# A change to a kernel

A Trainium2 kernel in raw Bass. Each change is traced through the code before it is run; then its result is given, and at the end why.

## The inputs

From the reference program:

~~~python
kernel_name = 'mk_gnn_ffn_d1_gnn_r8_3fff4c'
~~~

The reference program's inputs, by name, type and shape:

~~~text
x: float32 [12500, 256]
src: int32 [212500]
dst: int32 [212500]
edge_type_8: int32 [212500]
L0_gnn_weight: float32 [8, 256, 256]
L0_gnn_sl_w: float32 [256, 256]
L0_gnn_sl_b: float32 [256]
L0_ffn_W_fx: float32 [256, 512]
L0_ffn_b_fx: float32 [512]
L0_ffn_W_x: float32 [256, 512]
L0_ffn_b_x: float32 [512]
L0_ffn_W_slice: float32 [64, 64]
L0_ffn_b_slice: float32 [64]
L0_ffn_W_q: float32 [64, 64]
L0_ffn_W_k: float32 [64, 64]
L0_ffn_W_v: float32 [64, 64]
L0_ffn_W_out: float32 [512, 256]
L0_ffn_b_out: float32 [256]
L0_ffn_temperature: float32 [1, 8, 1, 1]
~~~

## The kernel

This version passes the check below. Parts that the changes do not touch are left out, as marked.

~~~python
from contextlib import ExitStack
import numpy as np
import concourse.bass as bass
from concourse import mybir
ALU = mybir.AluOpType
ACT = mybir.ActivationFunctionType
AX_X = mybir.AxisListType.X
F32 = mybir.dt.float32
BF16 = mybir.dt.bfloat16
I32 = mybir.dt.int32
U32 = mybir.dt.uint32
ENG = mybir.EngineType
P = 128
N, D, R, E = 12500, 256, 8, 212500
DH = D // P
EPS = 1e-5
TILES = -(-N // P)
NP = TILES * P
CH = 15
# ... lines 20 to 22 left out
MG = 8
MC = MG * CH
# ... lines 25 to 28 left out
TPB = TILES // PREPS
LAG = 5
# ... lines 31 to 34 left out
MW = D + 1
MP = 264
H, C, G = 8, 64, 64
HG = H * G
# ... lines 39 to 47 left out
def program(nc, x, src, dst, typ, w_rel, sl_w, sl_b, w_fx, b_fx, w_x, b_x, w_slice, b_slice,
# ... lines 49 to 55 left out
    with ExitStack() as whole:
        def sb(scope, name, shape, dt=F32):
            return scope.enter_context(nc.sbuf_tensor(name, shape, dt))
        def ps(scope, name, shape, dt=F32):
            return scope.enter_context(nc.psum_tensor(name, shape, dt))
        live = []
        def sem(name):
            live.append(nc.alloc_semaphore(name=name))
            return live[-1]
# ... lines 65 to 69 left out
        ident = sb(whole, "ident", [P, P])
        ones = sb(whole, "ones", [P, P])
# ... lines 72 to 74 left out
        with ExitStack() as graph:
# ... lines 76 to 79 left out
            with ExitStack() as scope:
                prepare(nc, scope, sb, ps, sem, passed, x, src, dst, typ, w_rel, sl_w, sl_b, table, base,
                        sums, starts, ident, ones, meta, w_sb, start_row, flag)
            release()
            with ExitStack() as scope:
                main_pass(nc, scope, sb, ps, sem, passed, table, base, sums, x1, slices, w_x, b_x, w_slice,
                          b_slice, temp, ident, ones, meta, w_sb, start_row, flag, tok, tok_sum)
            release()
        with ExitStack() as scope:
            token_stage(nc, scope, sb, ps, sem, w_fx, b_fx, w_q, w_k, w_v, w_out, ident, tok, tok_sum, mix)
        with ExitStack() as scope:
            output_pass(nc, scope, sb, ps, sem, b_out, x1, slices, out, ident, mix)
def prepare(nc, scope, sb, ps, sem, passed, x, src, dst, typ, w_rel, sl_w, sl_b, table, base, sums, starts,
            ident, ones, meta, w_sb, start_row, flag):
    x_t = sb(scope, "p_x", [P, TPB, D])
# ... lines 95 to 99 left out
    mv = sb(scope, "p_mv", [P, TPB, 2])
# ... lines 101 to 108 left out
    rows = sb(scope, "p_rows", [MC, 4, P])
# ... lines 110 to 118 left out
    first_of = sb(scope, "p_first_of", [MC, MG, CH])
# ... lines 120 to 161 left out
    def edges(a, turn, shift=0):
# ... lines 163 to 165 left out
    with nc.Block() as block:
# ... lines 167 to 209 left out
        def _(pool):
            nc.gpsimd.memset(ident[:, :], 0.0)
            nc.gpsimd.memset(first_of[:, :, :], 0.0)
            nc.gpsimd.memset(ones[:, :], 1.0).then_inc(const_ok, 1)
            pool.wait_ge(const_ok, 1)
            nc.gpsimd.affine_select(out=ident[:, :], in_=ident[:, :], compare_op=ALU.not_equal, fill=1.0,
                                    base=0, pattern=[[-1, P]], channel_multiplier=1).then_inc(masks_ok, 1)
            nc.gpsimd.affine_select(out=first_of[:, :, :], in_=first_of[:, :, :], compare_op=ALU.not_equal, fill=1.0,
                                    base=0, pattern=[[-CH, MG], [0, CH]], channel_multiplier=1).then_inc(masks_ok, 1)
            nc.gpsimd.memset(due[:, :], float(-NP)).then_inc(due_ok, 1)
            for n in range(MG):
                for k in range(TPB):
                    turns, g = divmod(k + LAG - 2, MG)
                    if g == n:
                        pool.wait_ge(due_ok, n + 1 - (n > (LAG - 3) % MG))
                        nc.gpsimd.affine_select(out=due[:, :], in_=due[:, :], compare_op=ALU.not_equal,
                                                fill=float(P * (k + 1) - turns * TPB * P), base=-n * CH,
# ... lines 227 to 229 left out
            def turn(i, first, last):
                for k in range(TPB):
# ... lines 232 to 234 left out
                    nc.gpsimd.tensor_tensor(xb[:, k, :], x_t[:, k, :], slb[:, :], ALU.add).then_inc(xb_ok, 1)
            several(pool, PREPS, turn)
        @block.vector
        def _(dve):
# ... lines 239 to 243 left out
            def convert(i, first):
# ... lines 245 to 248 left out
                nc.vector.tensor_copy(rows[:, :, :], raw[:, :, :]).then_inc(rows_ok, 1)
            def order(i, first):
# ... lines 251 to 254 left out
                nc.vector.tensor_tensor_reduce(junk[:, :], rows[:, 0, :], rows[:, 3, :], 1.0, 0.0, ALU.subtract,
                                               ALU.max, over[:, 0:1]).then_inc(bad_ok, 1)
            def window(i, first):
# ... lines 258 to 262 left out
                nc.vector.tensor_scalar(ow[:, 2:3], ow[:, 1:2], float(WIN - LOC), rows[:, 0, 0:1], ALU.add, ALU.min).then_inc(w_ok, 1)
            def half_key(i):
                nc.vector.scalar_tensor_tensor(out=key[:, 0, :], in0=rows[:, 1, :], scalar=float(LOC), in1=rows[:, 0, :],
                                               op0=ALU.mult, op1=ALU.add).then_inc(key_half, 1)
                nc.vector.tensor_scalar(key[:, 1, :], rows[:, 0, :], ow[:, 1:2], None, ALU.subtract).then_inc(planes_ok, 1)
            def offsets(i, first):
                dve.wait_ge(w_ok, i + 1)
                nc.vector.tensor_scalar(ow[:, 0:1], ow[:, 2:3], ow[:, 1:2], None, ALU.subtract).then_inc(off_ok, 1)
# ... lines 271 to 274 left out
            def full_key(i):
                dve.wait_ge(key_half, i + 1)
                nc.vector.tensor_scalar(key[:, 0, :], key[:, 0, :], ow[:, 2:3], None, ALU.subtract).then_inc(planes_ok, 1)
            def spans(i):
                for n, (start, width) in enumerate(((rows[:, 0, 0:1], LOC), (ow[:, 1:2], WIN))):
                    nc.vector.tensor_scalar(over[:, n + 1:n + 2], rows[:, 0, P - 1:P], float(N - 1), start,
                                            ALU.min, ALU.subtract).then_inc(bad_ok, 1)
                nc.vector.tensor_scalar(over[:, 3:4], due[:, :], ow[:, 1:2], None, ALU.subtract).then_inc(bad_ok, 1)
                dve.wait_ge(bad_ok, i * 9 + 4)
                nc.vector.tensor_scalar(due[:, :], due[:, :], float(TPB * P), None, ALU.add).then_inc(bad_ok, 1)
# ... lines 285 to 288 left out
                nc.vector.tensor_tensor(bad_sum[:, :], bad_sum[:, :], bad[:, :], ALU.add).then_inc(bad_added, 1)
            def turn(i, first, last):
# ... lines 291 to 298 left out
                for k in range(TPB):
# ... lines 300 to 302 left out
                    nc.vector.bn_aggr(mv[:, k, :], stats[:, k, :]).then_inc(mv_ok, 1)
                dve.wait_ge(mv_ok, n0 + TPB)
                nc.vector.tensor_scalar(var[:, :], mv[:, :, 1], EPS, None, ALU.add).then_inc(var_ok, 1)
# ... lines 306 to 313 left out
                for k in range(TPB):
# ... lines 315 to 317 left out
                    nc.vector.tensor_scalar(hn[:, k, :], x_t[:, k, :], mv[:, k, 0:1], rstd[:, k:k + 1],
                                            ALU.subtract, ALU.mult).then_inc(hn_ok, 1)
                spans(i)
                for k in range(TPB):
                    dve.wait_ge(own_ps, n0 + k + 1)
                    dve.wait_ge(xb_ok, n0 + k + 1)
                    nc.vector.tensor_tensor(own[:, k, :], p_own[:, k % 2, 0:D], xb[:, k, :], ALU.add).then_inc(own_ok, 1)
            several(dve, PREPS, turn)
            dve.wait_ge(bad_added, PREPS + 1)
            nc.vector.reduce_sum(bad_row[:, :], bad_sum[:, :], AX_X).then_inc(bad_rowed, 1)
# ... lines 328 to 348 left out
        def _(pe):
            pe.wait_ge(masks_ok, 2)
            pe.wait_ge(weights_in, 16 * (2 * DH + 1))
            for h in range(DH):
                for g in range(DH):
                    last = nc.tensor.transpose(p_own[:, h, g * P:(g + 1) * P], slw[:, g, h * P:(h + 1) * P], ident[:, :])
# ... lines 355 to 364 left out
            def turn(i, first, last):
# ... lines 366 to 368 left out
                nc.tensor.matmul(p_small[0:MC, 0:1], first_of[:, :, :].rearrange("p g c -> p (g c)"), rows[:, 0, 0:1],
                                 start=True, stop=True).then_inc(base_ps, 1)
                for k in range(TPB):
# ... lines 372 to 375 left out
                    for h in range(DH):
                        t = nc.tensor.transpose(p_hT[:, k % 2, h * P:(h + 1) * P], hn[:, k, h * P:(h + 1) * P], ident[:, :])
# ... lines 378 to 384 left out
                for n, plane in enumerate((rows[:, 2, :], key[:, 0, :], key[:, 1, :], rows[:, 0, :], rows[:, 1, :])):
                    t = nc.tensor.transpose(p_cols[:, n // 4, (n % 4) * P:(n % 4) * P + MC], plane, ident[0:MC, 0:MC])
                t.then_inc(cols_ps, 1)
            several(pe, PREPS, turn)
            pe.wait_ge(bad_rowed, 1)
# ... lines 390 to 401 stand in the diff
    zeros = sb(scope, "a_zeros", [P, DH * R * WIN])
    ones_bf = sb(scope, "a_ones_bf", [P, 1], BF16)
    p_chunk = ps(scope, "ap_chunk", [P, CR, 512])
    p_acc = ps(scope, "ap_acc", [P, 2, 512])
    p_tok = ps(scope, "sp_tok", [P, 4, D])
    p_lg = ps(scope, "sp_lg", [P, HG])
    p_x = ps(scope, "sp_x", [P, 512])
    p_sum = p_x[:, D:D + 4]
    wx = sb(scope, "s_wx", [P, DH, HG])
    wxT = sb(scope, "s_wxT", [C, H, P])
    ws = sb(scope, "s_ws", [C, G])
    bxT = sb(scope, "s_bxT", [C, H])
    bsl = sb(scope, "s_bsl", [1, G])
    brow = sb(scope, "s_brow", [1, HG])
    bfull = sb(scope, "s_bfull", [P, HG])
    wxs = sb(scope, "s_wxs", [P, DH, HG])
    tmp = sb(scope, "s_tmp", [P, H])
    rtmp = sb(scope, "s_rtmp", [P, H])
    real = sb(scope, "s_real", [P, TILES])
    m = sb(scope, "s_m", [P, MW])
    bs = sb(scope, "s_bs", [P, D])
    deg = sb(scope, "s_deg", [P, 2])
    xs = sb(scope, "s_xs", [P, D])
# ... lines 425 to 434 stand in the diff
    sw = sb(scope, "s_sw", [P, HG])
    one_idx = sb(scope, "g_idx", [P, 1], U32)
    row_idx = sb(scope, "g_row_idx", [P, 1], U32)
    dt = sb(scope, "g_dt", [P, 2])
    mask = sb(scope, "g_mask", [P, R])
# ... lines 440 to 446 left out
    msg = sb(scope, "g_msg", [P, MW])
    wide = sb(scope, "g_wide", [P, MP])
    consts = sem("a_consts")
    idx_ok = sem("a_idx_ok")
    kd_ok = sem("a_kd_ok")
# ... lines 452 to 457 stand in the diff
    res_ok = sem("a_res_ok")
    accumulated = sem("a_accumulated")
    g_idx_ok = sem("g_idx_ok")
    g_rows_in = sem("g_rows_in")
    g_dt_ok = sem("g_dt_ok")
# ... lines 463 to 478 left out
    tmp_ok = sem("s_tmp_ok")
# ... lines 480 to 487 left out
    var_ok = sem("s_var_ok")
    std_ok = sem("s_std_ok")
    rstd_ok = sem("s_rstd_ok")
    xn_ok = sem("s_xn_ok")
    xT_ps = sem("s_xT_ps")
# ... lines 493 to 499 stand in the diff
    sw_out = sem("s_sw_out")
    tok_ps = sem("s_tok_ps")
    sum_ok = sem("s_sum_ok")
    tok_ok = sem("s_tok_ok")
    def row(a):
        return a.rearrange("(a n) -> a n", a=1)
    def heads(a):
        return a.rearrange("p (h g) -> p h g", h=H)
# ... lines 508 to 514 stand in the diff
        sp.dma_start(m[:, :], sums[bass.ds(t * P, P), 0:MW]).then_inc(m_in, 16)
        sp.dma_start(bs[:, :], base[bass.ds(t * P, P), :]).then_inc(m_in, 16)
    def store_x1(sp, t):
        sp.wait_ge(xs_ok, t + 1)
        sp.dma_start(x1[bass.ds(t * P, P), :], xs[:, :]).then_inc(x1_out, 16)
# ... lines 520 to 526 stand in the diff
        if n == 1:
            dve.wait_ge(deg_ok, t * 2 + 1)
            nc.vector.reciprocal(deg[:, 1:2], deg[:, 0:1]).then_inc(deg_ok, 1)
        if n == 2:
            behind(dve, x1_out, t * 16)
            dve.wait_ge(deg_ok, t * 2 + 2)
            nc.vector.scalar_tensor_tensor(out=xs[:, :], in0=m[:, 0:D], scalar=deg[:, 1:2], in1=bs[:, :],
                                           op0=ALU.mult, op1=ALU.add).then_inc(xs_ok, 1)
        if n == 3:
            dve.wait_ge(xs_ok, t + 1)
            nc.vector.bn_stats(stats[:, :], xs[:, :]).then_inc(stats_ok, 1)
        if n == 4:
            dve.wait_ge(stats_ok, t + 1)
            dve.sem_inc(passed, 1)
            nc.vector.bn_aggr(mv[:, :], stats[:, :]).then_inc(mv_ok, 1)
# ... lines 542 to 584 stand in the diff
        nc.scalar.activation(dev[:, 1:2], dev[:, 0:1], ACT.Sqrt).then_inc(std_ok, 1)
    def copy_xT(act, t):
# ... lines 587 to 635 stand in the diff
        nc.gpsimd.memset(wide[:, :], 0.0).then_inc(consts, 1)
        nc.gpsimd.memset(below[:, :], 1.0).then_inc(consts, 1)
        pool.wait_ge(consts, 6)
        nc.gpsimd.affine_select(out=below[:, :], in_=below[:, :], compare_op=ALU.is_gt, fill=0.0, base=0,
                                pattern=[[-1, P]], channel_multiplier=1).then_inc(consts, 1)
        def turn(j, first, last):
            pool.wait_ge(g_idx_ok, j + 1)
            pool.sem_inc(passed, 1)
            pool.indirect_dma_start(out=rows[:, 0, 0, :], out_offset=None, in_=table,
# ... lines 645 to 649 left out
            pool.indirect_dma_start(out=sums, out_offset=bass.IndirectOffsetOnAxis(ap=row_idx[:, 0:1], axis=0),
                                    in_=wide[:, :], in_offset=None, compute_op=ALU.add).then_inc(g_scattered, 16)
# ... lines 652 to 654 left out
    def general_act(act):
        def turn(j, first, last):
# ... lines 657 to 663 left out
            nc.scalar.activation(gT[:, :, :], p_chunk[:, 1, 0:D].rearrange("p (h n) -> p h n", h=DH), ACT.Copy).then_inc(g_gT_ok, 1)
# ... lines 665 to 667 left out
            nc.scalar.activation(wide[:, 0:MW], p_lg[:, 0:MW], ACT.Copy).then_inc(g_wide_ok, 1)
        act.wait_ge(consts, 7)
        several(act, CHUNKS, turn)
        several(act, TILES, lambda t, first, last: tile_act_all(act, t))
    def general_dve(dve):
        dve.wait_ge(consts, 7)
        nc.vector.memset(msg[:, D:MW], 1.0).then_inc(g_before_ok, 1)
        def turn(j, first, last):
# ... lines 676 to 683 left out
            nc.vector.tensor_scalar(mask[:, :], count[:, 0:R], dt[:, 1:2], None, ALU.is_equal).then_inc(g_mask_ok, 1)
            if not first:
                dve.wait_ge(g_dst_ps, j)
            nc.vector.tensor_scalar(diag[:, :], ident[:, :], dt[:, 0:1], None, ALU.mult).then_inc(g_diag_ok, 1)
# ... lines 688 to 690 left out
            nc.vector.tensor_scalar(same[:, :], p_chunk[:, 0, 0:P], dt[:, 0:1], None, ALU.is_equal).then_inc(g_same_ok, 1)
            dve.wait_ge(g_same_ok, j + 1)
            dve.wait_ge(g_before_ok, j + 1)
            nc.vector.tensor_tensor_reduce(spill[:, :], same[:, :], below[:, :], 1.0, 0.0, ALU.mult, ALU.add,
# ... lines 695 to 697 left out
            nc.vector.tensor_tensor(pick[:, 2:3], dt[:, 0:1], trash[:, :], ALU.subtract).then_inc(g_pick_ok, 1)
            dve.wait_ge(g_pick_ok, j * 3 + 2)
            nc.vector.tensor_tensor(pick[:, 3:4], pick[:, 2:3], pick[:, 1:2], ALU.mult).then_inc(g_pick_ok, 1)
# ... lines 701 to 703 left out
            nc.vector.tensor_tensor(row_idx[:, :], pick[:, 3:4], trash[:, :], ALU.add).then_inc(g_row_idx_ok, 1)
            dve.wait_ge(g_mask_ok, j + 1)
            for r in range(R):
                dve.wait_ge(g_part_ps, j * R + r + 1)
                if r == 0:
                    if not first:
                        dve.wait_ge(g_comb_ps, j)
                    nc.vector.tensor_scalar(msg[:, 0:D], p_acc[:, 0, 0:D], mask[:, 0:1], None, ALU.mult).then_inc(g_msg_ok, 1)
                    continue
                dve.wait_ge(g_msg_ok, j * R + r)
                nc.vector.scalar_tensor_tensor(out=msg[:, 0:D], in0=p_acc[:, r % 2, 0:D], scalar=mask[:, r:r + 1],
                                               in1=msg[:, 0:D], op0=ALU.mult, op1=ALU.add).then_inc(g_msg_ok, 1)
        several(dve, CHUNKS, turn)
        several(dve, TILES, lambda t, first, last: tile_dve_all(dve, t))
    def general_pe(pe):
        pe.wait_ge(consts, 7)
        def turn(j, first, last):
# ... lines 721 to 723 left out
            nc.tensor.matmul(p_chunk[:, 0, 0:P], ones[:, :], diag[:, :], start=True, stop=True).then_inc(g_dst_ps, 1)
# ... lines 725 to 727 left out
            for h in range(DH):
                t = nc.tensor.transpose(p_chunk[:, 1, h * P:(h + 1) * P], rows[:, 0, 0, h * P:(h + 1) * P], ident[:, :])
            t.then_inc(g_turned, 1)
            pe.wait_ge(g_gT_ok, j + 1)
            for r in range(R):
                if not first or r >= 2:
                    pe.wait_ge(g_msg_ok, j * R + r - 1)
                for h in range(DH):
                    m = nc.tensor.matmul(p_acc[:, r % 2, 0:D], gT[:, h, :], w_sb[:, h, r, :], start=(h == 0), stop=(h == DH - 1))
# ... lines 737 to 740 left out
            nc.tensor.matmul(p_lg[:, 0:MW], same[:, :], msg[:, :], start=True, stop=True).then_inc(g_comb_ps, 1)
        several(pe, CHUNKS, turn)
        several(pe, TILES, lambda t, first, last: tile_pe_all(pe, t))
    def general_sp(sp):
        sp.wait_ge(g_scattered, CHUNKS * 16)
        load_tile(sp, 0)
        def turn(t, first, last):
            store_x1(sp, t)
            if not last:
                load_tile(sp, t + 1)
            store_slices(sp, t)
        several(sp, TILES, turn)
    with nc.Block() as block:
        @block.sync
        def _(sp):
# ... lines 756 to 758 left out
            for h in range(H):
                sp.dma_start(bxT[:, h:h + 1], b_x[h * C:(h + 1) * C].rearrange("(c a) -> c a", a=1)).then_inc(w_in, 16)
            sp.dma_start(bsl[:, :], row(b_slice)).then_inc(w_in, 16)
            sp.dma_start(tmp[:, :], temp.rearrange("a h b c -> (a b c) h").to_broadcast((P, H))).then_inc(w_in, 16)
            general = sp.value_load(flag[0:1, 0:1], min_val=0, max_val=1)
            with sp.If(general == 0):
                def load_behind(t, step):
                    sp.wait_ge(accumulated, (step - 2) * 16)
                    load_tile(sp, t)
# ... lines 768 to 781 stand in the diff
                        load_behind(t + 1, min(t + 1 - (TILES - LAG + 1) + GROUPS, GROUPS + 2))
                    store_slices(sp, t)
            with sp.Else():
                general_sp(sp)
            sp.wait_ge(x1_out, TILES * 16)
            sp.wait_ge(sw_out, TILES * 16)
        @block.gpsimd
        def _(pool):
            nc.gpsimd.iota(count[:, :], pattern=[[1, P]], base=0, channel_multiplier=0,
                           allow_small_or_imprecise_dtypes=True).then_inc(consts, 1)
            nc.gpsimd.memset(zeros[:, :], 0.0).then_inc(consts, 1)
            nc.gpsimd.memset(ones_bf[:, :], 1.0).then_inc(consts, 1)
            nc.gpsimd.memset(real[:, :], 1.0).then_inc(real_ok, 1)
            pool.wait_ge(real_ok, 1)
            nc.gpsimd.affine_select(out=real[:, :], in_=real[:, :], compare_op=ALU.is_gt, fill=0.0, base=N,
                                    pattern=[[-P, TILES]], channel_multiplier=-1).then_inc(real_ok, 1)
            general = pool.value_load(flag[0:1, 0:1], min_val=0, max_val=1)
            with pool.If(general == 0):
                def accumulate(g, b):
                    start = pool.value_load(start_row[0:1, 1, bass.ds(g * CH, 1)], min_val=0, max_val=NP)
                    pool.wait_ge(res_ok, g + 1)
                    pool.sem_inc(passed, 1)
                    pool.dma_start(sums[bass.ds(start, WIN), 0:MW], res[:, b, :], accum_op=ALU.add).then_inc(accumulated, 16)
                def turn(i, first, last):
                    for place in range(MG):
                        b = place % 2
                        g = i * MG + place
                        pool.wait_ge(idx_ok, g + 1)
                        pool.sem_inc(passed, 1)
                        for c in range(CH):
                            if not (first and place < 2):
                                pool.wait_ge(summed, (g - 2) * CH + c + 1)
# ... lines 814 to 816 left out
                                if c == CH - 1:
                                    pool.wait_ge(accumulated, (g - 1) * 16)
                                    pool.sem_inc(passed, 1)
                            pool.indirect_dma_start(
                                out=rows[:, b, c, :], out_offset=None, in_=table,
# ... lines 822 to 830 left out
        def _(act):
            act.wait_ge(consts, 3)
            general = act.value_load(flag[0:1, 0:1], min_val=0, max_val=1)
            with act.If(general == 0):
                def lists(g, b):
                    nc.scalar.activation(idx[:, b, :], meta[:, 0, bass.ds(g * CH, CH)], ACT.Copy).then_inc(idx_ok, 1)
                    nc.scalar.activation(kd[:, b, :, :], meta[:, 1:3, bass.ds(g * CH, CH)], ACT.Copy).then_inc(kd_ok, 1)
                def clear(g, b):
                    nc.scalar.activation(acc[:, b, :, :].rearrange("p a n -> p (a n)"), zeros[:, :], ACT.Copy).then_inc(acc_zero, 1)
                def collect(g, b, early):
                    if not early:
                        act.wait_ge(accumulated, (g - 1) * 16)
                    act.wait_ge(msg_ok, g + 1)
                    nc.scalar.activation(res[:, b, 0:D], p_acc[:, b, 0:D], ACT.Copy)
                    nc.scalar.activation(res[:, b, D:MW], p_acc[:, b, D:MW], ACT.Copy).then_inc(res_ok, 1)
                for n in range(2):
                    lists(n, n)
                    clear(n, n)
                def turn(i, first, last):
# ... lines 850 to 872 stand in the diff
                for t in range(TILES - LAG + 1, TILES):
                    tile_act_all(act, t)
            with act.Else():
                general_act(act)
        @block.vector
        def _(dve):
            nc.vector.memset(tok_sum[:, :], 0.0).then_inc(sum_ok, 1)
            dve.wait_ge(consts, 3)
            dve.wait_ge(real_ok, 2)
            dve.wait_ge(w_in, 16 * (DH + H + 3))
            nc.vector.tensor_scalar(tmp[:, :], tmp[:, :], 0.1, 5.0, ALU.max, ALU.min).then_inc(tmp_ok, 1)
# ... lines 884 to 889 stand in the diff
                dve.wait_ge(wx_ps, 2 * h + 2)
                nc.vector.tensor_tensor(heads(wxs[:, h, :]), heads(p_lg[:, :]), per_head(rtmp[:, :]), ALU.mult).then_inc(wx_ok, 1)
            dve.wait_ge(wx_ps, 2 * DH + 1)
            nc.vector.tensor_tensor(heads(brow[:, :]), heads(p_x[0:1, :]), per_head(rtmp[0:1, :], 1), ALU.mult).then_inc(wx_ok, 1)
            dve.wait_ge(wx_ps, 2 * DH + 2)
            nc.vector.tensor_copy(bfull[:, :], p_x[:, :]).then_inc(wx_ok, 1)
# ... lines 896 to 909 stand in the diff
                        dve.wait_ge(acc_zero, g + 1)
                    if not (early and c == 0):
                        dve.wait_ge(added, q)
# ... lines 913 to 945 stand in the diff
            nc.vector.tensor_copy(tok[:, :, :], p_tok[:, :, :]).then_inc(tok_ok, 1)
            dve.wait_ge(tok_ok, 1)
            dve.wait_ge(sum_ok, TILES + 1)
        @block.tensor
        def _(pe):
            pe.wait_ge(w_in, 16 * (DH + H + 3))
            for h in range(DH):
                if h:
                    pe.wait_ge(wx_ok, 2 * h)
                for n in range(H):
                    e = nc.tensor.transpose(p_tok[0:C, n // 2, (n % 2) * P:(n % 2 + 1) * P], wx[:, h, n * C:(n + 1) * C], ident[:, :])
                e.then_inc(wx_ps, 1)
                pe.wait_ge(wx_ok, 2 * h + 1)
                for n in range(H):
                    e = nc.tensor.matmul(p_lg[:, n * G:(n + 1) * G], wxT[:, n, :], ws[:, :], start=True, stop=True)
                e.then_inc(wx_ps, 1)
            for n in range(H):
                nc.tensor.matmul(p_x[0:1, n * G:(n + 1) * G], bxT[:, n:n + 1], ws[:, :], start=True, stop=False)
                e = nc.tensor.matmul(p_x[0:1, n * G:(n + 1) * G], ones[0:1, 0:1], bsl[:, :], start=False, stop=True)
            e.then_inc(wx_ps, 1)
            pe.wait_ge(wx_ok, 2 * DH + 1)
            nc.tensor.matmul(p_x[:, :], ones[0:1, :], brow[:, :], start=True, stop=True).then_inc(wx_ps, 1)
            pe.wait_ge(wx_ok, 2 * DH + 2)
# ... lines 969 to 980 stand in the diff
                                             start=(n == 0), stop=(n == DH * R - 1))
                    if k == SPAN - 1:
                        e.then_inc(msg_ok, 1)
                def turn(i, first, last):
                    for place in range(MG):
# ... lines 986 to 1019 stand in the diff
    wfx = sb(scope, "t_wfx", [P, DH, HG])
    bfx = sb(scope, "t_bfx", [1, HG])
    wqkv = sb(scope, "t_wqkv", [C, 3, C])
    wo = sb(scope, "t_wo", [C, H, D])
# ... lines 1024 to 1029 left out
    sc = sb(scope, "t_sc", [G, H, G])
    sm = sb(scope, "t_sm", [G, 3, H])
    aT = sb(scope, "t_aT", [G, H, G])
    vw = sb(scope, "t_vw", [G, H, D])
# ... lines 1034 to 1041 left out
    def per_head(a):
        return a.rearrange("p (h a) -> p h a", a=1).to_broadcast((G, H, G))
    with nc.Block() as block:
# ... lines 1045 to 1053 left out
        def _(dve):
            nc.vector.tensor_scalar(den[:, 0, :], tok_sum[:, :], 1e-5, None, ALU.add).then_inc(el, 1)
# ... lines 1056 to 1058 left out
            nc.vector.tensor_tensor(tn[:, :, 0:D], tok[:, :, :], den[:, 1, :].rearrange("p (j a) -> p j a", a=1).to_broadcast((P, 4, D)),
                                    ALU.mult)
            nc.vector.tensor_tensor(tn[:, :, D], tok_sum[:, :], den[:, 1, :], ALU.mult).then_inc(el, 1)
# ... lines 1062 to 1070 left out
            nc.vector.tensor_scalar(sc[:, :, :], p_c[0:G, :].rearrange("p (h k) -> p h k", h=H), C ** -0.5, None, ALU.mult).then_inc(el, 1)
            dve.wait_ge(el, 7)
            nc.vector.reduce_max(sm[:, 0, :], sc[:, :, :], AX_X).then_inc(el, 1)
            dve.wait_ge(el, 8)
            nc.vector.tensor_tensor(sc[:, :, :], sc[:, :, :], per_head(sm[:, 0, :]), ALU.subtract).then_inc(el, 1)
            dve.wait_ge(exped, 1)
            nc.vector.reduce_sum(sm[:, 1, :], sc[:, :, :], AX_X).then_inc(el, 1)
# ... lines 1078 to 1080 left out
            nc.vector.tensor_tensor(sc[:, :, :], sc[:, :, :], per_head(sm[:, 2, :]), ALU.mult).then_inc(el, 1)
            dve.wait_ge(mm, 5)
            nc.vector.tensor_copy(vw[:, :, :], p_vw[0:G, :, :].rearrange("p a (b d) -> p (a b) d", d=D)).then_inc(el, 1)
            dve.wait_ge(mm, 6)
            nc.vector.tensor_copy(aT[:, :, :], p_a[0:G, 0, :].rearrange("p (h g) -> p h g", h=H)).then_inc(el, 1)
# ... lines 1086 to 1089 left out
        def _(act):
            act.wait_ge(el, 9)
            nc.scalar.activation(sc[:, :, :], sc[:, :, :], ACT.Exp).then_inc(exped, 1)
        @block.tensor
        def _(pe):
            pe.wait_ge(el, 3)
            for j in range(4):
                for h in range(DH):
                    nc.tensor.transpose(p_a[:, h, j * P:(j + 1) * P], tn[:, j, h * P:(h + 1) * P], ident[:, :])
                m = nc.tensor.matmul(p_b[0:1, j * P:(j + 1) * P], tn[:, j, D:D + 1], ident[:, :], start=True, stop=True)
# ... lines 1100 to 1102 left out
            for n in range(H):
# ... lines 1104 to 1113 left out
            for n in range(H):
                own = slice(n * C, (n + 1) * C)
                m = nc.tensor.matmul(p_c[0:G, own], qkv[:, 0, own], qkv[:, 1, own], start=True, stop=True)
            m.then_inc(mm, 1)
            for n in range(H):
                m = nc.tensor.matmul(p_vw[0:G, n // 2, (n % 2) * D:(n % 2 + 1) * D], qkv[:, 2, n * C:(n + 1) * C], wo[:, n, :], start=True, stop=True)
            m.then_inc(mm, 1)
            pe.wait_ge(el, 12)
            for n in range(H):
                m = nc.tensor.transpose(p_a[0:G, 0, n * G:(n + 1) * G], sc[:, n, :], ident[0:G, 0:G])
            m.then_inc(mm, 1)
            pe.wait_ge(el, 14)
            for n in range(H):
                m = nc.tensor.matmul(p_vw[(n % 2) * G:(n % 2 + 1) * G, n // 4, (n // 2 % 2) * D:(n // 2 % 2 + 1) * D], aT[:, n, :], vw[:, n, :],
                                     start=True, stop=True)
            m.then_inc(mm, 1)
def output_pass(nc, scope, sb, ps, sem, b_out, x1, slices, out, ident, mix):
# ... lines 1131 to 1148 left out
    with nc.Block() as block:
        @block.sync
        def _(sp):
# ... lines 1152 to 1165 left out
            several(sp, TILES // U, turn)
            for k in range(U):
                sp.wait_ge(out_out[k], 16 * (TILES // U))
        @block.gpsimd
        def _(pool):
            pool.wait_ge(bo_in, 16)
            def turn(i, first, last):
                for k in range(U):
# ... lines 1174 to 1177 left out
                    nc.gpsimd.tensor_tensor(xb[:, k, :], xt[:, k, :], bo[:, :], ALU.add).then_inc(xb_ok, 1)
            several(pool, TILES // U, turn)
        @block.tensor
        def _(pe):
            def turn_slices(i, k, first):
# ... lines 1183 to 1186 left out
                for j in range(4):
                    m = nc.tensor.transpose(p_T[:, k % 3, j * P:(j + 1) * P], sl[:, k, j * P:(j + 1) * P], ident[:, :])
# ... lines 1189 to 1203 left out
            several(pe, TILES // U, turn)
        @block.scalar
        def _(act):
# ... lines 1207 to 1213 left out
            several(act, TILES // U, turn)
        @block.vector
        def _(dve):
            def turn(i, first, last):
                for k in range(U):
# ... lines 1219 to 1223 left out
                    nc.vector.tensor_tensor(ot[:, k, :], p_o[:, k % 3, 0:D], xb[:, k, :], ALU.add).then_inc(ot_ok, 1)
            several(dve, TILES // U, turn)
def kernel(x, src, dst, edge_type_8, L0_gnn_weight, L0_gnn_sl_w, L0_gnn_sl_b, L0_ffn_W_fx, L0_ffn_b_fx,
# ... lines 1227 to 1230 left out
    def filled(a, rows, value):
        a = np.ascontiguousarray(a)
        full = np.full((rows,) + a.shape[1:], value, a.dtype)
# ... lines 1234 to 1255 left out
~~~

## The check

Each version is built for the chip and then run in the instruction-level simulator with its race detector on. The run must end, and the outputs must be finite and agree with the reference within bounds. A version can fail by a data race, a semaphore race, a deadlock, NaN or inf, wrong values, a read of memory that it has not written, or a refusal by the build. The simulator fills memory that was never written with NaN and refuses most reads of bytes that still belong to an earlier tile.

## Change 1, to the kernel above

~~~diff
--- before.py
+++ after.py
@@ -390,12 +390,13 @@
             nc.tensor.matmul(p_small[0:1, 0:1], bad_row[:, :], ones[0:MC, 0:1], start=True, stop=True).then_inc(bad_ps, 1)
 def main_pass(nc, scope, sb, ps, sem, passed, table, base, sums, x1, slices, w_x, b_x, w_slice, b_slice, temp,
               ident, ones, meta, w_sb, start_row, flag, tok, tok_sum):
+    STEPS = 2 * CH + 3
     SR, CR = 5, 2
     rows = sb(scope, "a_rows", [P, 2, CH, D])
     idx = sb(scope, "a_idx", [P, 2, CH], U32)
     kd = sb(scope, "a_kd", [P, 2, 2, CH])
     spot = sb(scope, "a_spot", [P, SR, P])
-    hits = sb(scope, "a_hits", [P, SR, P], BF16)
+    hits = sb(scope, "a_hits", [P, 2, P], BF16)
     acc = sb(scope, "a_acc", [P, 2, DH * R, WIN])
     res = sb(scope, "a_res", [P, 2, MW])
     count = sb(scope, "a_count", [P, P])
@@ -425,10 +426,10 @@
     stats = sb(scope, "s_stats", [P, 6])
     mv = sb(scope, "s_mv", [P, 2])
     dev = sb(scope, "s_dev", [P, 3])
-    xn = sb(scope, "s_xn", [P, D])
+    xn = sb(scope, "s_xn", [P, TPB, D])
     xT = sb(scope, "s_xT", [P, DH, P])
     lg = sb(scope, "s_lg", [P, HG])
-    top = sb(scope, "s_top", [P, 2, H])
+    least = sb(scope, "s_least", [P, H])
     ex = sb(scope, "s_ex", [P, HG])
     tot = sb(scope, "s_tot", [P, H])
     inv = sb(scope, "s_inv", [P, 2, H])
@@ -452,6 +453,8 @@
     acc_zero = sem("a_acc_zero")
     gathered = [[sem(f"a_gathered{b}_{c}") for c in range(CH)] for b in range(2)]
     built = sem("a_built")
+    counted = sem("a_counted")
+    deg_ps = sem("a_deg_ps")
     summed = sem("a_summed")
     added = sem("a_added")
     msg_ok = sem("a_msg_ok")
@@ -493,7 +496,7 @@
     xT_ok = sem("s_xT_ok")
     lg_ps = sem("s_lg_ps")
     lg_ok = sem("s_lg_ok")
-    top_ok = sem("s_top_ok")
+    least_ok = sem("s_least_ok")
     ex_ok = sem("s_ex_ok")
     inv_ok = sem("s_inv_ok")
     sw_ok = sem("s_sw_ok")
@@ -508,7 +511,7 @@
     def per_head(a, rows=P):
         return a.rearrange("p (h a) -> p h a", a=1).to_broadcast((rows, H, G))
     def behind(eng, semaphore, count):
-        if not (isinstance(count, int) and count == 0):
+        if not (isinstance(count, int) and count <= 0):
             eng.wait_ge(semaphore, count)
     def load_tile(sp, t):
         behind(sp, xs_ok, t)
@@ -520,7 +523,7 @@
     def store_slices(sp, t):
         sp.wait_ge(sw_ok, t + 1)
         sp.dma_start(slices[bass.ds(t * P, P), :], sw[:, :]).then_inc(sw_out, 16)
-    def tile_dve_early(dve, t, n):
+    def tile_dve(dve, t, k, n):
         if n == 0:
             dve.wait_ge(m_in, t * 32 + 32)
             nc.vector.tensor_scalar(deg[:, 0:1], m[:, D:MW], 1.0, None, ALU.max).then_inc(deg_ok, 1)
@@ -542,43 +545,38 @@
         if n == 5:
             dve.wait_ge(mv_ok, t + 1)
             nc.vector.tensor_scalar(dev[:, 0:1], mv[:, 1:2], EPS, None, ALU.add).then_inc(var_ok, 1)
-        if n == 7:
+        if n == 9:
             dve.wait_ge(std_ok, t + 1)
             nc.vector.reciprocal(dev[:, 2:3], dev[:, 1:2]).then_inc(rstd_ok, 1)
-        if n == 8:
-            behind(dve, tok_ps, t)
+        if n == 10:
+            behind(dve, tok_ps, t - 1)
             dve.wait_ge(rstd_ok, t + 1)
-            nc.vector.tensor_scalar(xn[:, :], xs[:, :], mv[:, 0:1], dev[:, 2:3], ALU.subtract, ALU.mult).then_inc(xn_ok, 1)
-        if n == 12:
+            nc.vector.tensor_scalar(xn[:, k, :], xs[:, :], mv[:, 0:1], dev[:, 2:3], ALU.subtract, ALU.mult).then_inc(xn_ok, 1)
+        if n == CH + 1:
             behind(dve, ex_ok, t)
             dve.wait_ge(lg_ps, t + 1)
             nc.vector.tensor_tensor(lg[:, :], p_lg[:, :], bfull[:, :], ALU.add).then_inc(lg_ok, 1)
-        if n == 13:
+        if n == CH + 2:
             dve.wait_ge(lg_ok, t + 1)
-            nc.vector.reduce_max(top[:, 0, :], heads(lg[:, :]), AX_X).then_inc(top_ok, 1)
-        if n == 14:
-            dve.wait_ge(top_ok, t * 2 + 1)
-            nc.vector.tensor_scalar(top[:, 1, :], top[:, 0, :], -1.0, None, ALU.mult).then_inc(top_ok, 1)
-    def tile_dve_late(dve, t, n):
-        if n == 1:
+            nc.vector.tensor_reduce(least[:, :], heads(lg[:, :]), AX_X, ALU.min).then_inc(least_ok, 1)
+        if n == CH + 7:
             dve.wait_ge(ex_ok, t + 1)
             nc.vector.reciprocal(inv[:, 0, :], tot[:, :]).then_inc(inv_ok, 1)
-        if n == 2:
+        if n == CH + 8:
             dve.wait_ge(inv_ok, t * 2 + 1)
             nc.vector.tensor_scalar(inv[:, 1, :], inv[:, 0, :], real[:, bass.ds(t, 1)], None, ALU.mult).then_inc(inv_ok, 1)
-        if n == 3:
+        if n == CH + 9:
             behind(dve, sw_out, t * 16)
+            behind(dve, tok_ps, t)
             dve.wait_ge(inv_ok, t * 2 + 2)
             nc.vector.tensor_tensor(heads(sw[:, :]), heads(ex[:, :]), per_head(inv[:, 1, :]), ALU.mult).then_inc(sw_ok, 1)
-        if n == 9:
+        if n == 2 * CH + 2:
             dve.wait_ge(sum_ok, t + 1)
             dve.wait_ge(tok_ps, t + 1)
             nc.vector.tensor_tensor(tok_sum[:, :], tok_sum[:, :], p_sum, ALU.add).then_inc(sum_ok, 1)
-    def tile_dve_all(dve, t):
-        for n in range(15):
-            tile_dve_early(dve, t, n)
-        for n in range(15):
-            tile_dve_late(dve, t, n)
+    def tile_dve_all(dve, t, k=0):
+        for n in range(STEPS):
+            tile_dve(dve, t, k, n)
     def deviation(act, t):
         act.wait_ge(var_ok, t + 1)
         behind(act, rstd_ok, t)
@@ -587,49 +585,56 @@
         act.wait_ge(xT_ps, t + 1)
         nc.scalar.activation(xT[:, :, :], p_x[:, 0:D].rearrange("p (h n) -> p h n", h=DH), ACT.Copy).then_inc(xT_ok, 1)
     def exponentials(act, t):
-        act.wait_ge(top_ok, t * 2 + 2)
+        act.wait_ge(least_ok, t + 1)
         behind(act, sw_ok, t)
         for h in range(H):
-            e = nc.scalar.activation(ex[:, h * G:(h + 1) * G], lg[:, h * G:(h + 1) * G], ACT.Exp,
-                                     bias=top[:, 1, h:h + 1], accum_out=tot[:, h:h + 1])
+            e = nc.scalar.activation(ex[:, h * G:(h + 1) * G], lg[:, h * G:(h + 1) * G], ACT.Exp, scale=-1.0,
+                                     bias=least[:, h:h + 1], accum_out=tot[:, h:h + 1])
         e.then_inc(ex_ok, 1)
     def tile_act_all(act, t):
         deviation(act, t)
         copy_xT(act, t)
         exponentials(act, t)
-    def turn_tile(pe, t):
-        pe.wait_ge(sum_ok, t + 1)
-        pe.wait_ge(xn_ok, t + 1)
+    def tile_pe(pe, t, k, n):
+        if n == 11:
+            pe.wait_ge(sum_ok, t + 1)
+            pe.wait_ge(xn_ok, t + 1)
+            for h in range(DH):
+                e = nc.tensor.transpose(p_x[:, h * P:(h + 1) * P], xn[:, k, h * P:(h + 1) * P], ident[:, :])
+            e.then_inc(xT_ps, 1)
         for h in range(DH):
-            e = nc.tensor.transpose(p_x[:, h * P:(h + 1) * P], xn[:, h * P:(h + 1) * P], ident[:, :])
-        e.then_inc(xT_ps, 1)
-    def logits(pe, t):
-        behind(pe, lg_ok, t)
-        pe.wait_ge(xT_ok, t + 1)
-        for h in range(DH):
-            e = nc.tensor.matmul(p_lg[:, :], xT[:, h, :], wxs[:, h, :], start=(h == 0), stop=(h == DH - 1))
-        e.then_inc(lg_ps, 1)
-    def tokens(pe, t):
-        pe.wait_ge(sum_ok, t + 1)
-        pe.wait_ge(sw_ok, t + 1)
-        for j in range(4):
-            nc.tensor.matmul(p_tok[:, j, :], sw[:, j * P:(j + 1) * P], xn[:, :],
-                             start=(isinstance(t, int) and t == 0 and j % 2 == 0), stop=False, skip_group_check=True)
-        for j in range(4):
-            e = nc.tensor.matmul(p_sum[:, j:j + 1], sw[:, j * P:(j + 1) * P], ones[:, 0:1], start=True, stop=True)
-        e.then_inc(tok_ps, 1)
-    def tile_pe_all(pe, t):
-        turn_tile(pe, t)
-        logits(pe, t)
-        tokens(pe, t)
-    def tile_at(i, place):
-        if place < LAG - 1:
-            return None if isinstance(i, int) and i == 0 else i * TPB + place + TPB + 1 - LAG - TPB
-        return None if place == LAG - 1 else i * TPB + place - LAG
-    def tile_before(i, place):
-        if place:
-            return tile_at(i, place - 1)
-        return None if isinstance(i, int) and i == 0 else i * TPB + MG - 1 - LAG - TPB
+            if n == 13 + h:
+                behind(pe, lg_ok, t)
+                pe.wait_ge(xT_ok, t + 1)
+                e = nc.tensor.matmul(p_lg[:, :], xT[:, h, :], wxs[:, h, :], start=(h == 0), stop=(h == DH - 1))
+                if h == DH - 1:
+                    e.then_inc(lg_ps, 1)
+        if n in (CH + 12, 2 * CH):
+            pe.wait_ge(sw_ok, t + 1)
+            for j in (0, 1) if n < 2 * CH else (2, 3):
+                nc.tensor.matmul(p_tok[:, j, :], sw[:, j * P:(j + 1) * P], xn[:, k, :],
+                                 start=(isinstance(t, int) and t == 0 and j % 2 == 0), stop=False, skip_group_check=True)
+        if n == 2 * CH:
+            pe.wait_ge(sum_ok, t + 1)
+            for j in range(4):
+                e = nc.tensor.matmul(p_sum[:, j:j + 1], sw[:, j * P:(j + 1) * P], ones[:, 0:1], start=True, stop=True)
+            e.then_inc(tok_ps, 1)
+    def tile_pe_all(pe, t, k=0):
+        for n in range(STEPS):
+            tile_pe(pe, t, k, n)
+    def tiles_beside(i, place):
+        found = []
+        for back in range(3):
+            turn, at = (i, place - back) if place >= back else (i - 1, place - back + MG)
+            if at == LAG - 1:
+                continue
+            k = at - LAG if at >= LAG else at - LAG + MG
+            if at < LAG:
+                turn = turn - 1
+            if isinstance(i, int) and i == 0 and (at < LAG or place < back):
+                continue
+            found.append((turn * TPB + k, k, back * CH))
+        return found
     def general_pool(pool):
         nc.gpsimd.iota(trash[:, :], pattern=[[0, 1]], base=TRASH, channel_multiplier=1,
                        allow_small_or_imprecise_dtypes=True).then_inc(consts, 1)
@@ -768,14 +773,14 @@
                 load_behind(0, LAG)
                 def turn(i, first, last):
                     for place in range(MG):
-                        t = tile_at(i, place)
-                        if t is None:
-                            continue
-                        store_x1(sp, t)
-                        ahead = 2 if place == LAG - 2 else 1
-                        load_behind(t + 1, i * MG + place + ahead)
-                        store_slices(sp, t)
+                        for t, k, step in tiles_beside(i, place)[::-1]:
+                            if step == 0:
+                                store_x1(sp, t)
+                                load_behind(t + 1, i * MG + place + (2 if place == LAG - 2 else 1))
+                            if step == CH:
+                                store_slices(sp, t)
                 several(sp, PREPS, turn)
+                store_slices(sp, TILES - LAG)
                 for t in range(TILES - LAG + 1, TILES):
                     store_x1(sp, t)
                     if t < TILES - 1:
@@ -850,23 +855,27 @@
                     for place in range(MG):
                         g = i * MG + place
                         b = place % 2
-                        t, before = tile_at(i, place), tile_before(i, place)
-                        if before is not None:
-                            exponentials(act, before)
+                        work = tiles_beside(i, place)
                         early = first and place == 0
                         final = last and place == MG - 1
                         if not early and not final:
                             act.wait_ge(summed, g * CH)
                             act.sem_inc(passed, 1)
                             lists(g + 1, 1 - b)
-                        if t is not None:
-                            deviation(act, t)
-                            copy_xT(act, t)
+                        for t, k, step in work:
+                            if step == CH:
+                                exponentials(act, t)
+                        for t, k, step in work:
+                            if step == 0:
+                                deviation(act, t)
                         if not early:
-                            if not final:
-                                act.wait_ge(msg_ok, g)
-                                clear(g + 1, 1 - b)
                             collect(g - 1, 1 - b, first and place <= 2)
+                        for t, k, step in work:
+                            if step == 0:
+                                copy_xT(act, t)
+                        if not early and not final:
+                            act.wait_ge(msg_ok, g)
+                            clear(g + 1, 1 - b)
                 several(act, PREPS, turn)
                 exponentials(act, TILES - LAG)
                 collect(GROUPS - 1, 1, False)
@@ -884,6 +893,8 @@
             dve.wait_ge(tmp_ok, 1)
             nc.vector.reciprocal(rtmp[:, :], tmp[:, :]).then_inc(tmp_ok, 1)
             dve.wait_ge(tmp_ok, 2)
+            nc.vector.tensor_scalar(rtmp[:, :], rtmp[:, :], -1.0, None, ALU.mult).then_inc(tmp_ok, 1)
+            dve.wait_ge(tmp_ok, 3)
             for h in range(DH):
                 dve.wait_ge(wx_ps, 2 * h + 1)
                 nc.vector.tensor_copy(wxT[:, :, :], p_tok[0:C, :, :].rearrange("p a (b n) -> p (a b) n", n=P)).then_inc(wx_ok, 1)
@@ -896,14 +907,21 @@
             dve.wait_ge(wx_ok, 2 * DH + 2)
             general = dve.value_load(flag[0:1, 0:1], min_val=0, max_val=1)
             with dve.If(general == 0):
-                def build(g, b, c, fresh):
+                def build(g, b, c, fresh, new):
                     q = g * CH + c
                     if c == 0:
                         dve.wait_ge(kd_ok, g + 1)
                     if not fresh:
                         dve.wait_ge(summed, q - SR + 1)
-                    nc.vector.tensor_scalar(spot[:, c % SR, :], count[:, :], kd[:, b, 0, c:c + 1], None, ALU.is_equal)
-                    nc.vector.tensor_scalar(hits[:, c % SR, :], count[:, :], kd[:, b, 1, c:c + 1], None, ALU.is_equal).then_inc(built, 1)
+                    nc.vector.tensor_scalar(spot[:, c % SR, :], count[:, :], kd[:, b, 0, c:c + 1], None, ALU.is_equal).then_inc(built, 1)
+                    if c == 0:
+                        if not new:
+                            dve.wait_ge(deg_ps, g - 1)
+                        nc.vector.tensor_scalar(hits[:, b, :], count[:, :], kd[:, b, 1, 0:1], None, ALU.is_equal).then_inc(counted, 1)
+                    else:
+                        dve.wait_ge(counted, q)
+                        nc.vector.scalar_tensor_tensor(out=hits[:, b, :], in0=count[:, :], scalar=kd[:, b, 1, c:c + 1], in1=hits[:, b, :],
+                                                       op0=ALU.is_equal, op1=ALU.add).then_inc(counted, 1)
                 def add(g, b, c, slot, at, early):
                     q = g * CH + c
                     if c == 0:
@@ -913,33 +931,33 @@
                     dve.wait_ge(summed, q + 1)
                     a = acc[:, b, :, bass.ds(at, LOC)]
                     nc.vector.tensor_tensor(a, a, p_chunk[:, slot, 0:D].rearrange("p (a l) -> p a l", l=LOC), ALU.add).then_inc(added, 1)
-                build(0, 0, 0, True)
-                build(0, 0, 1, True)
+                build(0, 0, 0, True, True)
+                build(0, 0, 1, True, True)
                 def turn(i, first, last):
                     for place in range(MG):
                         g = i * MG + place
                         b = place % 2
                         early = first and place == 0
-                        t, before = tile_at(i, place), tile_before(i, place)
+                        work = tiles_beside(i, place)
                         _, at = nc.values_load_multi_w_load_instructions(
                             start_row[0:1, 0, bass.ds(g * CH, CH)], engines=(ENG.DVE,), min_val=0, max_val=WIN - LOC,
                             skip_runtime_bounds_check_because="the offsets are clamped, and the flag is clear")
                         for n in range(CH):
                             c = (n + 2) % CH
                             if n < CH - 2:
-                                build(g, b, c, early and c < SR)
+                                build(g, b, c, early and c < SR, first and place < 2)
                             elif not (last and place == MG - 1):
-                                build(g + 1, 1 - b, c, False)
-                            if before is not None:
-                                tile_dve_late(dve, before, n)
-                            if t is not None:
-                                tile_dve_early(dve, t, n)
+                                build(g + 1, 1 - b, c, False, first and place == 0)
+                            for t, k, step in work:
+                                tile_dve(dve, t, k, step + n)
                             add(g, b, n, (place * CH + n) % CR, at[n], early)
                 several(dve, PREPS, turn)
-                for n in range(CH):
-                    tile_dve_late(dve, TILES - LAG, n)
+                for n in range(CH, STEPS):
+                    if n < 2 * CH:
+                        tile_dve(dve, TILES - LAG - 1, MG - 2 - LAG, n + CH)
+                    tile_dve(dve, TILES - LAG, MG - 1 - LAG, n)
                 for t in range(TILES - LAG + 1, TILES):
-                    tile_dve_all(dve, t)
+                    tile_dve_all(dve, t, t % TPB)
             with dve.Else():
                 general_dve(dve)
             dve.wait_ge(tok_ps, TILES)
@@ -969,12 +987,14 @@
             pe.wait_ge(consts, 3)
             general = pe.value_load(flag[0:1, 0:1], min_val=0, max_val=1)
             with pe.If(general == 0):
-                FIRST, SPAN = 2, 9
+                FIRST, SPAN = 1, 10
                 def messages(g, b, c, early):
                     if c == FIRST:
                         pe.wait_ge(added, (g + 1) * CH)
                         if not early:
                             pe.wait_ge(res_ok, g - 1)
+                        pe.wait_ge(counted, (g + 1) * CH)
+                        nc.tensor.matmul(p_acc[:, b, D:MW], hits[:, b, :], ones_bf[:, :], start=True, stop=True).then_inc(deg_ps, 1)
                     k = c - FIRST
                     for n in range(k * DH * R // SPAN, (k + 1) * DH * R // SPAN):
                         e = nc.tensor.matmul(p_acc[:, b, 0:D], acc[:, b, n, :], w_sb[:, n // R, n % R, :],
@@ -986,34 +1006,30 @@
                         g = i * MG + place
                         b = place % 2
                         early = first and place < 2
-                        t, before = tile_at(i, place), tile_before(i, place)
+                        work = tiles_beside(i, place)
                         for c in range(CH):
                             q = g * CH + c
                             pe.wait_ge(built, q + 1)
                             pe.wait_ge(gathered[b][c], (i * MG + place - b) * 8 + 16)
                             if not (early and b == 0 and c < CR):
                                 pe.wait_ge(added, q - CR + 1)
-                            if c == 0 and not early:
-                                pe.wait_ge(res_ok, g - 1)
                             for h in range(DH):
-                                nc.tensor.matmul(p_chunk[:, (place * CH + c) % CR, h * P:(h + 1) * P], rows[:, b, c, h * P:(h + 1) * P],
-                                                 spot[:, c % SR, :], start=True, stop=True)
-                            nc.tensor.matmul(p_acc[:, b, D:MW], hits[:, c % SR, :], ones_bf[:, :],
-                                             start=(c == 0), stop=(c == CH - 1)).then_inc(summed, 1)
+                                m = nc.tensor.matmul(p_chunk[:, (place * CH + c) % CR, h * P:(h + 1) * P], rows[:, b, c, h * P:(h + 1) * P],
+                                                     spot[:, c % SR, :], start=True, stop=True)
+                            m.then_inc(summed, 1)
                             if FIRST <= c < FIRST + SPAN and not (early and b == 0):
                                 messages(g - 1, 1 - b, c, first and place <= 2)
-                            if c == 6 and before is not None:
-                                tokens(pe, before)
-                            if c == 11 and t is not None:
-                                turn_tile(pe, t)
-                            if c == 13 and t is not None:
-                                logits(pe, t)
+                            for t, k, step in work:
+                                tile_pe(pe, t, k, step + c)
                 several(pe, PREPS, turn)
                 for c in range(FIRST, FIRST + SPAN):
                     messages(GROUPS - 1, 1, c, False)
-                tokens(pe, TILES - LAG)
+                for n in range(CH, STEPS):
+                    if n < 2 * CH:
+                        tile_pe(pe, TILES - LAG - 1, MG - 2 - LAG, n + CH)
+                    tile_pe(pe, TILES - LAG, MG - 1 - LAG, n)
                 for t in range(TILES - LAG + 1, TILES):
-                    tile_pe_all(pe, t)
+                    tile_pe_all(pe, t, t % TPB)
             with pe.Else():
                 general_pe(pe)
 def token_stage(nc, scope, sb, ps, sem, w_fx, b_fx, w_q, w_k, w_v, w_out, ident, tok, tok_sum, mix):
~~~

### Trace

1. Hunks in order.
- `main_pass` head: `STEPS = 33`; `hits` goes from `[P, 5, P]` to `[P, 2, P]` bf16.
- `xn` gains seven slots; `top` becomes `least`.
- Semaphores `counted`, `deg_ps` and `least_ok` are new; `behind` skips counts `<= 0`.
- The DVE tile helpers merge into `tile_dve`, steps 0 to 32; the maximum becomes a minimum of negated logits.
- `exponentials` uses `scale=-1.0` and `bias=least`.
- The PE helpers merge into `tile_pe`, steps 11, 13, 14, 27 and 30; `tiles_beside` replaces `tile_at` and `tile_before`.
- The SP and ACT loops follow `tiles_beside`; `rtmp` is negated.
- `build` accumulates `hits`; the degree matmul moves into `messages`; `FIRST, SPAN = 1, 10`; tails are rewritten.

2. Constants. `TILES = -(-12500 // 128) = 98`. The tails begin at `TILES - LAG + 1 = 94`, and the last looped tile is 93. With MG = 8 and place 7 mapping to k = 2, tile 93 = 13 * 7 + 2, which fits TPB = 7 and PREPS = 14.

3. Do the tile indices agree with the old ones? For place < 4 the new form gives `(i - 1) * 7 + place + 3 = i * 7 + place - 4`, and the old form also gave `i * 7 + place - 4`. For place 5 to 7 both give `i * 7 + place - 5`. Place 4 starts no tile. For i = 0, place 5 starts tile 0, place 6 starts tile 1 and place 7 starts tile 2. The tail uses k = 1 for tile 92 and k = 2 for tile 93, and `94 % 7 = 3`. The indices close.

4. Are the `hits` guarded? Slot b holds group g's counts. `build` at c = 0 waits `deg_ps >= g - 1`, so the degree matmul of group g - 2 has finished reading the slot. Each later c waits `dve.wait_ge(counted, q)`, which is q earlier increments, the previous write included. PE reads after `counted >= (g + 1) * CH`. Counts reach at most 15, exact in bf16. For g + 1 built at n = 13 of group g, the wait is `deg_ps >= g`, met by `messages(g - 1)` at c = 1 of the same group. That needs `added >= g * 15`, posted by the end of group g - 1 on DVE. No cycle here.

5. Does the degree matmul's `start=True` damage the message sum in the same bank of `p_acc`? It is issued before the n = 0 message matmul, which itself clears the bits. The Trainium skill's PSUM page says that only bits are cleared and bytes not written keep their data, so column D keeps its degree. The bank was free: `res_ok >= g - 1` is waited before it. Closed.

6. Does the softmax sign hold? `rtmp` is multiplied by -1 behind `tmp_ok` 2, and readers follow the wait on 3. Both `wxs` and `brow` take the negated factor, so `lg` is the negative logit. `exp(-lg + least)` is `exp(logit - max logit)`. `least` is written at step 17, and ACT waits `least_ok >= t + 1`. The values are right.

7. Does the `p_x` and `sum_ok` ordering still work with three places per tile? Among the writers and waiters are:
- `nc.vector.memset(tok_sum[:, :], 0.0).then_inc(sum_ok, 1)`: one.
- `n == 2 * CH + 2`: `nc.vector.tensor_tensor(tok_sum..., p_sum, ALU.add).then_inc(sum_ok, 1)`: one per tile, at step 32, after `dve.wait_ge(tok_ps, t + 1)`.
- `n == 11` on PE: `pe.wait_ge(sum_ok, t + 1)`.
- `n == 2 * CH` on PE: the `p_sum` matmuls and `e.then_inc(tok_ps, 1)`.
The final `dve.wait_ge(sum_ok, TILES + 1)` confirms one increment from the memset and one per tile.

8. First trips on the fast branch, i = 0.
- Place 5: tile 0, step 11 at c = 11 waits `sum_ok >= 1`. The memset gives 1; it passes. Logits of tile 0 follow at c = 13 and 14.
- Place 6: `tiles_beside(0, 6)` gives (1, 1, 0) and (0, 0, 15). At c = 11, tile 1 is at step 11 and waits `sum_ok >= 2`.
- The second increment is tile 0's step 32 on DVE. Tile 0 has offset 30 at place 7, so it comes at n = 2 of place 7, and it needs `tok_ps >= 1`.
- `tok_ps` of tile 0 is posted by PE at step 30, which is place 7, c = 0.
PE stands at place 6, c = 11. Place 7, c = 0 is later in the same PE stream.

9. Could anything else release it? Tile 0's step 27 on PE at place 6, c = 12 is also behind the wait, and posts nothing to `tok_ps`. No other printed line increments `sum_ok` or `tok_ps`. The old form put `tokens(before)` at c = 6 and its sum at n = 9 of the same place, ahead of `turn_tile` at c = 11. That explains why the count t + 1 worked there: tile t - 1 was finished within tile t's place, or before it. Now it finishes one place later, at tile t + 1's start. The same holds for every consecutive pair, such as i = 5, places 1 and 2. Only the pair around place 4 escapes: the tile from place 3 has step 30 at place 5, c = 0, before tile k = 0's step 11.

10. How do the other engines stop? DVE at place 6 does sums for later chunks until `summed` stops: PE has issued chunks to c = 11, whose `summed` precedes the tile work, so DVE blocks in `add` at n = 12 on `summed` for a chunk never issued. ACT waits in `copy_xT(act, 1)` for `xT_ps >= 2`. Pool stops on `summed` behind them. The cycle is PE waiting on DVE, which waits on PE.

11. The other new waits, briefly. `behind(dve, tok_ps, t - 1)` at step 10 asks for tile t - 2, whose step 30 is at c = 0 of the same place: met. `behind(dve, tok_ps, t)` at step 24 asks for tile t - 1, posted at c = 0 of that place: met. SP issues `store_slices(0)` at place 6 before `store_x1(1)`; `sw_ok` for tile 0 comes at n = 9, and nothing DVE does before that needs the later store. Only the step 11 count is out of line.

12. Does the branch matter? In the general branch `tile_pe_all` runs all steps of one tile before the next, so `sum_ok >= t + 1` can be met there. The flag's writer is left out; the pipelined branch is taken when it is clear. SBUF grows by about 5 KiB, mainly `xn`, and the total cannot be formed.

13. Forecast. On the fast path the PE wait at tile 1, step 11 needs an increment that depends on a later PE instruction, on every schedule. No certain earlier fault was found in the ring, PSUM or softmax changes. The run is expected to hang in the first turn, at place 6, with the unseen flag and space total as the remaining doubt.

Verdict before the run: it deadlocks (chance of passing: 4 in 100).

### Result

The version deadlocked.

~~~text
DeadlockException: Deadlock detected!
simulate(): machine quiescent with 7 timeline(s) still parked — deadlock:
  Core 0: PE waits for DVE, DVE waits for PE.
  The program has branches, so an instruction said to be still to come may never run.
  Core 0: PE is stuck at I-12551 (EventSemaphore, just before kernel.py:603): s_sum_ok (Sem185) is 1 and must be >= 2. DVE I-6769 (TensorTensor, kernel.py:576) would add 1, but comes 34 instructions after I-16468, where DVE is stuck; 23 more instructions would add to it.
  Core 0: DVE is stuck at I-16468 (FusedRegOps, just before kernel.py:933): a_summed (Sem138) is 102 and must be >= 103. PE I-12558 (Matmult, kernel.py:1017) would add 1, but comes 5 instructions after I-12551, where PE is stuck; 257 more instructions would add to it.
  Core 0: PL is stuck at I-2359 (EventSemaphore): a_idx_ok (Sem102) is 8 and must be >= 9. ACT I-4412 (Activation, kernel.py:841) would add 1, but comes 3 instructions after I-4407, where ACT is stuck; 15 more instructions would add to it.
  Core 0: SP is stuck at I-1292 (DMACopy, kernel.py:525): s_sw_ok (Sem182) is 1 and must be >= 2. DVE I-6877 (TensorTensor, kernel.py:572) would add 1, but comes 78 instructions after I-16468, where DVE is stuck; 22 more instructions would add to it.
  Core 0: ACT is stuck at I-4407 (Activation, kernel.py:586): s_xT_ps (Sem175) is 1 and must be >= 2. PE I-12553 (Matmult, kernel.py:603) would add 1, but comes 2 instructions after I-12551, where PE is stuck; 22 more instructions would add to it.
~~~

## Trying a fix

Step 8 found it: PE's `s_sum_ok` is 1 and must be >= 2 at tile 1's step 11, while tile 0's sum needs PE's later step 30. Waiting for t suffices: tile t - 2's sum precedes these transposes, and tile t - 1's `p_sum` write follows them.

~~~diff
--- before.py
+++ after.py
@@ -598,5 +598,5 @@
     def tile_pe(pe, t, k, n):
         if n == 11:
-            pe.wait_ge(sum_ok, t + 1)
+            behind(pe, sum_ok, t)
             pe.wait_ge(xn_ok, t + 1)
             for h in range(DH):
~~~

Count t is posted at n = 2 of the same place, before step 11. After the place 4 gap, in the tail and in the general branch, `p_sum` of tile t - 1 is already written; there `xn_ok` follows its DVE read in program order. Step 30 keeps t + 1, so no sum is overwritten unread. No space is added. A later fault hidden by the hang, above all in the left-out Pool lines, is the main risk; passing is likely. Chance of passing: 82 in 100.

The patched version passed the check.

The run confirms that the patch cures the cycle; the patched version was not run on a chip. "tile t - 1's `p_sum` write follows them" fails after the place 4 gap, in the tail and in the general branch, as the forecast allows. There the direct wait for that sum is given up, and `xn_ok`, posted later on DVE, orders its read before the transposes. "Count t is posted at n = 2 of the same place" holds only where tiles t - 2, t - 1 and t start at three consecutive places; for tiles that start at place 5 or 6, in the tail and in the general branch it is posted earlier, which also meets the wait. No hunk was tested alone.

## Why change 1 failed

A wait must not need a later instruction of its own queue; the rule comes from the code and the message. The previous kernel had the same count, protected by `tokens(pe, before)` at `c == 6` and the sum at n = 9 of the same place, ahead of `turn_tile` at 11. The same waits would hang a chip (not run).

The trace in hindsight. Steps 7 to 9 decided it: the step 11 wait against step 30 one place later.

Step 10 is false in "Pool stops on `summed` behind them": Pool is stuck on `a_idx_ok`, 8 where 9 is needed, because ACT's `lists` for that group comes after the `copy_xT` where ACT is stuck. Its PE, DVE and ACT stops match the message.

Step 9's "Only the pair around place 4 escapes" holds inside the loop alone: in the tail, from the pair of tiles 93 and 94 on, each tile's sum also comes before the next tile's step 11. Step 11's places miss the gap: after the first turn, for a tile that starts at place 5 or 6, step 30 of tile t - 2 is one place earlier than it says, and so is that of tile t - 1 for a tile that starts at place 5. Both waits are met all the same.

Step 2's PREPS = 14 and step 12's flag rested on left-out lines. The result settles that the kernel built, so space sufficed, and that the pipelined branch was taken. The pass of the patched version bears out step 11's "Only the step 11 count is out of line" as far as that branch runs.

To carry over. When a software pipeline's stages are spread over more places, recount each cross-engine wait against the place where its producer now sits, and check that the producer does not itself need a later instruction of the waiting engine.
